# A change to a kernel

A Trainium2 kernel in raw Bass. Each change is traced through the code before it is run; then its result is given, and at the end why.

## The inputs

From the reference program:

~~~python
kernel_name = 'mk_early_fusion_embed_d1_tok_img2048_r4_3ef0eb'
~~~

The reference program's inputs, by name, type and shape:

~~~text
x: float32 [4, 128, 64, 2]
x_txt: int32 [4, 512]
L0_tok_log_dt: float32 [128, 2]
L0_tok_Lambda: float32 [64, 2]
L0_txt_emb_table: float32 [50257, 128]
L0_txt_conv_w: float32 [128, 128, 3]
L0_txt_conv_b: float32 [128]
L0_txt_spos0: float32 [128, 128]
L0_txt_spos1: float32 [128, 128]
L0_attn_q_weight: float32 [512, 512]
L0_attn_k_weight: float32 [512, 512]
L0_attn_v_weight: float32 [512, 512]
L0_attn_o_weight: float32 [512, 512]
L0_attn_q_bias: float32 [512]
L0_attn_k_bias: float32 [512]
L0_attn_v_bias: float32 [512]
L0_attn_o_bias: float32 [512]
L0_ffn_gate_w: float32 [8, 512]
L0_ffn_gate_b: float32 [8]
L0_ffn_w1: float32 [8, 1024, 512]
L0_ffn_b1: float32 [8, 1024]
L0_ffn_w2: float32 [8, 512, 512]
L0_ffn_b2: float32 [8, 512]
~~~

## The kernel

This version passes the check below. Parts that the changes do not touch are left out, as marked.

~~~python
from contextlib import ExitStack
import numpy as np
import concourse.bass as bass
from concourse import mybir
P = 128
F32 = mybir.dt.float32
BF16 = mybir.dt.bfloat16
I32 = mybir.dt.int32
U32 = mybir.dt.uint32
ALU = mybir.AluOpType
ACT = mybir.ActivationFunctionType
AX = mybir.AxisListType
B, H_SSM, N_SSM, L = 4, 128, 64, 512
D_EMB = 128
COMPS = 5
T = COMPS * P
TOK = B * T
TILES = TOK // P
HEADS, HD = 32, 16
CHUNK = 64
NCH = TOK // CHUNK
IT = L // P
EXP_N, TOPK = 8, 2
EPS_LN = 1e-5
MAGIC = 1.5 * 2.0 ** 23
QMAX = 7.0
STEPS_J, STEPS_I = 32, 16
TRIG = STEPS_J + 2 * STEPS_I
HALF_TURN = np.float32(0.4999998)
class Chain:
    def __init__(self, eng, sem):
        self.eng, self.sem, self.n = eng, sem, 0
    def __call__(self, ins):
        ins.then_inc(self.sem, 1)
        self.n += 1
        self.eng.wait_ge(self.sem, self.n)
def shape_constants():
    c = {}
    c["ident"] = np.eye(P, dtype=np.float32)
    depth = D_EMB // 2
    pos = np.arange(L, dtype=np.float32)[:, None]
    dep = (np.arange(depth, dtype=np.float32)[None, :] / np.float32(depth)).astype(np.float32)
    rates = (np.float32(1.0) / np.power(np.float32(10000.0), dep)).astype(np.float32)
    ang = (pos * rates).astype(np.float32)
    c["posenc"] = np.concatenate([np.sin(ang), np.cos(ang)], axis=-1).astype(np.float32)
    j = np.arange(STEPS_J, dtype=np.float32)
    i = STEPS_J * np.arange(STEPS_I, dtype=np.float32)
    tv = np.concatenate([j, i, i])
    sv = np.concatenate([np.full(STEPS_J, STEPS_J - 1.0), np.full(2 * STEPS_I, float(L - STEPS_J))])
    top = np.arange(P) < N_SSM
    turns = np.zeros((P, 3), np.float32)
    turns[top] = (0.25, 0.25, 0.5)
    turns[~top] = (0.0, 0.5, -0.25)
    c["ssm_steps"] = np.broadcast_to(np.stack([tv, sv]), (P, 2, TRIG)).astype(np.float32)
    quarter = np.broadcast_to(np.array([0.0, np.pi / 2, 0.0], np.float32), (P, 3))
    c["ssm_phase"] = np.stack([turns, turns * np.float32(2 * np.pi), turns + HALF_TURN, turns - HALF_TURN, quarter],
                              axis=1).astype(np.float32)
    half = (np.arange(NCH)[:, None] % 2 == (np.arange(P)[None, :] >= CHUNK)).astype(np.float32)
    own = (np.arange(NCH)[:, None] // 2 == np.arange(TILES)[None, :]).astype(np.float32)
# ... lines 60 to 66 stand in the diff
    return c
def early_fusion_kernel(nc, a, out):
    ctx = ExitStack()
    with ctx:
        def sb(name, shape, dt=F32, c=ctx):
            return c.enter_context(nc.sbuf_tensor(name, shape, dt))
        def dram(name, shape, dt=F32):
            return nc.dram_tensor(name, shape, dt, kind="Internal").ap()
        d_q = dram("d_q", (3, B * L, T), BF16)
        d_k = dram("d_k", (3, B * L, T), BF16)
        d_v = dram("d_v", (B * HEADS // 4, P, COMPS, 4 * 32))
        d_o = dram("d_o", (B * HEADS // 4, 4 * 32, T))
# ... lines 79 to 85 stand in the diff
        slot_row = sb("slot_row", [P, COLS], I32)
        slot_prob = sb("slot_prob", [P, COLS])
        ident = sb("ident", [P, P])
        identb = sb("identb", [P, P], BF16)
        ones = sb("ones", [P, P])
        hs = sb("hs", [P, TILES, L])
        wTq = [sb(f"wTq{n}", [P, IT, L], BF16) for n in range(4)]
        sw = sb("sw", [P, 4, IT])
        swrow = sb("swrow", [P, 2, L])
        mv = sb("mv", [P, TILES, 2])
        with nc.cleanup_on_exit():
            build_rows(nc, a, locals())
        project(nc, a, locals())
        shared = sb("shared", [P, 3 * IT * L])
        den = shared[:, 0:2 * IT * T].rearrange("p (n i t) -> p n i t", n=2, i=IT)
        w_first = shared[:].bitcast(BF16)
        s_w = [[ctx.enter_context(nc.semaphore(f"expert_weights{k}_in{c}")) for k in (1, 2)] for c in range(RING)]
        s_acc = ctx.enter_context(nc.semaphore("residual_out"))
        s_xg = [ctx.enter_context(nc.semaphore(f"rows_gathered{c}")) for c in range(RING)]
        xg = [wTq[c][:].rearrange("p i o -> p (i o)").rearrange("p (q x) -> p q x", q=UNIT // P) for c in range(RING)]
        def gather(pool, n):
            for q in range(tiles_in(n)):
                j = first_tile(n) + q
                pool.indirect_dma_start(xg[n % RING][:, q], None, d_x2, bass.IndirectOffsetOnAxis(slot_token[:, j:j + 1], 0)
                                        ).then_inc(s_xg[n % RING], 16)
        def load_expert(sp, n, w, free=lambda k: None):
            e = sp.value_load(unit_e[0:1, n:n + 1], min_val=0, max_val=EXP_N - 1)
            for k, at, end in ((0, 0, 2 * WPART), (1, 2 * WPART, 3 * WPART)):
                free(k)
                sp.dma_start(w[:, at:end], d_w[bass.ds(e, 1), :, at:end].rearrange("e p w -> p (e w)")
                             ).then_inc(s_w[n % RING][k], 16)
        middle = ctx.enter_context(ExitStack())
        xT4 = sb("xT4", [P, B, IT, T], c=middle)
        sums = sb("sums", [B * HEADS, T], c=middle)
# ... lines 120 to 136 left out
def build_rows(nc, a, g):
# ... lines 138 to 140 left out
    with ctx:
        def sb(name, shape, dt=F32):
            return ctx.enter_context(nc.sbuf_tensor(name, shape, dt))
        def sem(name):
            return nc.alloc_semaphore(name=name)
# ... lines 146 to 188 left out
        ring = sb("ring", [P, 2, 3, CH * TRIG])
# ... lines 190 to 212 left out
        def _(sp):
            sp.dma_start(ids[:], a["ids"]).then_inc(s_ids, 16)
            sp.dma_start(ldt[:], a["log_dtT"].rearrange("r h -> (r h)").partition_broadcast(P).rearrange(
# ... lines 216 to 236 left out
        def _(act):
            chain = Chain(act, c_act)
            def ssm_sines(q):
                X0, X1, X2 = tables(q)
                act.wait_ge(s_ang, q + 1)
                for n, cols in enumerate(BLOCKS):
                    act.activation(X2[:, :, cols], X1[:, :, cols], ACT.Sin, scale=-float(2 * np.pi),
# ... lines 244 to 275 left out
            for m in range(3):
                act.activation(tz[:, m], kz[:, m], ACT.Sin, scale=-float(2 * np.pi), bias=phase[:, 4, m:m + 1]
# ... lines 278 to 397 left out
        def _(dve):
# ... lines 399 to 443 left out
            chain(dve.tensor_scalar(z2[:, :, 1], z2[:, :, 0], float(L), None, ALU.mult))
            dve.memset(em[:, 1], 0.0).then_inc(s_z, 1)
            turn = float(1 / (2 * np.pi))
# ... lines 447 to 452 left out
            for m, ph in enumerate((0.0, 0.25, 0.0)):
                ins = dve.tensor_scalar(kz[:, m], kz[:, m], ph + float(HALF_TURN), ph - float(HALF_TURN), ALU.min, ALU.max)
# ... lines 455 to 506 left out
            for b in range(B):
                dve.scalar_tensor_tensor(emb[:, b * TT:(b + 1) * TT], emb[:, b * TT:(b + 1) * TT],
                                         float(np.sqrt(np.float32(D_EMB))), pe_t[:], ALU.mult, ALU.add).then_inc(s_x, 1)
# ... lines 510 to 556 left out
        def sb(name, shape, dt=F32):
            return ctx.enter_context(nc.sbuf_tensor(f"{name}{tag}", shape, dt))
# ... lines 559 to 627 left out
class GroupQuantizer:
    NB = T // CHUNK
    def __init__(self, nc, ctx, ident, ones, ps_t, ps_b, tag, batches):
        def sb(name, shape, dt=F32):
            return ctx.enter_context(nc.sbuf_tensor(f"{name}{tag}", shape, dt))
        def sem(name):
            return ctx.enter_context(nc.semaphore(f"{name}{tag}"))
# ... lines 635 to 663 left out
    def scales(self, dve, chain, k, ready):
# ... lines 665 to 684 left out
        chain(dve.tensor_scalar(bits(self.tp[:]), bits(self.tp[:]), -1.0, float(2 * UNITY), ALU.mult, ALU.add))
# ... lines 686 to 706 left out
def project(nc, a, g):
# ... lines 708 to 711 left out
    with ctx:
        def sb(name, shape, dt=F32):
            return ctx.enter_context(nc.sbuf_tensor(name, shape, dt))
        def sem(name):
            return ctx.enter_context(nc.semaphore(name))
# ... lines 717 to 758 left out
        def _(sp):
            for n, w in enumerate("qkv"):
                sp.dma_start(wTf[:, n], a[f"{w}_wT"].rearrange("(i p) o -> p i o", p=P)).then_inc(s_in, 16)
                sp.dma_start(bias[:, n], a[f"L0_attn_{w}_bias"].partition_broadcast(NCH)).then_inc(s_in, 16)
# ... lines 763 to 944 left out
def attend(nc, a, g):
# ... lines 946 to 949 left out
    GH = 4
    NG = B * HEADS // GH
    KT = T // P
    REST = T - 512
# ... lines 954 to 964 left out
    R = 4
# ... lines 966 to 968 left out
    with ctx:
        def sb(name, shape, dt=F32):
            return ctx.enter_context(nc.sbuf_tensor(name, shape, dt))
        def sem(name):
            return ctx.enter_context(nc.semaphore(name))
# ... lines 974 to 1008 left out
        def behind(bank, units, c, s):
            at = (R + c % R) * units + s
            return next(d for d in range(1, at) if bank(*divmod(at - d, units)) == bank(c, s))
# ... lines 1012 to 1079 left out
        def _(pe):
            def first_pass(i, c, slot, static=False, turn=TURN):
                u, n, d = c % R, M1 * num(i, c) + slot, behind(first_bank, M1, c, slot)
# ... lines 1083 to 1103 left out
            def second_pass(i, c, s, static=False):
                u, n, d = c % R, U2 * num(i, c) + s, behind(second_bank, U2, c, s)
# ... lines 1106 to 1119 left out
            def add_values(i, c, kt):
# ... lines 1121 to 1125 left out
                for at, n in PIECES:
                    for h in range(GH):
                        rows = slice(32 * h, 32 * h + 32)
                        col = 512 * h + at if at < 512 else 512 * GH + REST * h
                        mm = pe.matmul(pv[rows, at:at + n], vs[u][:, kt, rows], src[:, col:col + n],
# ... lines 1131 to 1204 left out
                act.copy(osb[u][:], pv[:, 0:T]).then_inc(s_oev, 1)
            def put_max(i, c, at=TURN):
                u = c % 2
                act.wait_ge(s_mfree, M1 * (num(i, c) + 1) + at + 1)
                act.dma_start(qs[c % R][MROW:MROW + 1].rearrange("p h (k t) -> p (h k) t", k=KT),
                              nmT[u][:]).then_inc(s_nm[u], 16)
            def group(i, c, first=False, put=TURN):
                for s in range(U2):
                    exps(i, c, s)
                    if s == CTX_AT and not first:
                        copy_context(i, c - 1)
                    if s == PUT_AT and put is not None:
                        put_max(i, c + 1, at=put)
            put_max(0, 0)
            group(0, 0, first=True)
            with act.Fori(0, NI - 1) as i:
                for c in range(1, R + 1):
                    group(i, c)
            for c in range(1, R):
                group(NI - 1, c, put=None if c + 1 == R else TURN if c + 2 < R else 0)
            copy_context(NI - 1, R - 1)
UNIT = 256
RING = 3
WPART = 2 * IT * L
COLS = (TOK * TOPK - EXP_N) // P + EXP_N
SINGLES = EXP_N + 1
DOUBLES = (COLS - SINGLES) // 2
UNITS = DOUBLES + SINGLES
PER_RING = COLS // SINGLES
def tiles_in(n):
    return 1 if n % RING == RING - 1 else 2
def tiles_before(i, c=0):
    return PER_RING * i + 2 * c
# ... lines 1238 to 1251 stand in the diff
    load_expert, w_first, d_acc, s_acc = g["load_expert"], g["w_first"], g["d_acc"], g["s_acc"]
    d_bias, gather = g["d_bias"], g["gather"]
    s_ctx, s_sumin, s_rs, s_rout = g["s_ctx"], g["s_sumin"], g["s_rs"], g["s_rout"]
    load_context, load_inverses = g["load_context"], g["load_inverses"]
    LATE = slice(EARLY * HEADS, B * HEADS)
    unit_e, slot_token, slot_row, slot_prob = g["unit_e"], g["slot_token"], g["slot_row"], g["slot_prob"]
    NB = Quantizer.NB
    ctx = ExitStack()
    with ctx:
        def sb(name, shape, dt=F32):
            return ctx.enter_context(nc.sbuf_tensor(name, shape, dt))
        def sem(name):
            return ctx.enter_context(nc.semaphore(name))
        qF = sb("qF4", [P, 2, IT, T], BF16)
        wTo = sb("wTo", [P, IT, L])
        bias = sb("bias_o", [NB, L])
        Bt = sb("Bt_o", [NB, 2, L])
        gw = sb("gw", [P, IT, EXP_N])
        gbias = sb("gbias", [P, EXP_N])
        no8_row = sb("no8_row", [P, EXP_N])
        tri, lane_no = (sums[:, n * P:(n + 1) * P] for n in range(2))
        unit_no = sb("unit_no", [1, UNITS])
# ... lines 1274 to 1280 stand in the diff
        xn = sb("xn4", [P, COMPS, L])
        xb = sb("xb4", [P, 2, COMPS, 2, L], BF16)
        x2T = sb("x2T", [P, 2, IT, P])
        bst = sb("bst4", [P, COMPS, 6])
        mv = sb("mv4", [P, TILES, 2])
        sd = sb("sd4", [P, TILES])
        lg, M1, M2, wk, wk2 = (sb(n, [P, TILES, EXP_N]) for n in ("lg", "M1", "M2", "wk", "wk2"))
        m1, m2, ix = (sb(n, [P, TILES]) for n in ("m1", "m2", "ix"))
        e8 = [sb(f"e8_{n}", [P, EXP_N]) for n in range(5)]
        share8, incl8 = (sb(n, [P, 2, EXP_N]) for n in ("share8", "incl8"))
        ends8 = sb("ends8", [P, 2, EXP_N])
        loose = sb("loose", [P, 1])
        idf, empty = (x[:].rearrange("p t e -> p (t e)")[:, 0:COLS] for x in (M1, M2))
        prest = wk[:].rearrange("p t e -> p (t e)")[:, 0:TOPK * TILES]
        slf, slc = sb("slf", [P, 2, TILES]), sb("slc", [P, 2, TILES])
        NS = 5
        cmp = sb("cmp", [1, UNITS, 2 * EXP_N])
        ue, ub = sb("ue", [1, UNITS]), sb("ub", [1, UNITS])
        PAIRS = TOPK * TILES
        bits = xT[:].rearrange("p b i t -> p (b i t)").bitcast(BF16)
        lane_is = bits[:, 0:PAIRS * P].rearrange("p (n l) -> p n l", n=PAIRS)
        col_is = bits[:, PAIRS * P:PAIRS * (P + NS * COLS)].rearrange("p (n s c) -> p n s c", n=PAIRS, s=NS)
        ps = ctx.enter_context(nc.psum_tensor("p4", [P, 8, 512], F32))
        quant = Quantizer(nc, ctx, ident, ones, ps[:, 6], ps[:, 6, P:], "_ctx")
        s_unit = sem("unit_experts_ready")
        s_in, s_rin = sem("o_inputs_in"), sem("router_inputs_in")
        c_dve = sem("p4_dve_chain")
        s_q, s_bmm, s_bt, s_omm, s_o, s_h2 = (sem(n) for n in (
            "ctx_quantized", "o_bias_products", "o_bias_rows", "o_products", "o_rows", "residual_added"))
        s_bout, s_badd = ([sem(f"{n}{u}") for u in range(2)] for n in ("o_bias_out", "o_bias_added"))
        s_var, s_std, s_xn, s_turn, s_x2T, s_lg = (sem(n) for n in (
            "variances4", "deviations4", "normed4", "turned4", "normed_turned4", "logits"))
        s_x2 = [sem(f"normed_out{n}") for n in range(2)]
        s_xh, s_xl = sem("normed_hi"), sem("normed_lo")
        s_m, s_rank, s_d, s_e, s_place, s_token = (sem(n) for n in (
            "choices", "ranks", "logit_gap", "gap_exp", "places_ready", "tokens_of_slots"))
        s_tok = sem("slot_tokens_ready")
        block = ctx.enter_context(nc.Block())
        ORDER = [("q", 0), ("q", 1), ("o", 0), ("q", 2), ("n", 0), ("o", 1), ("q", 3), ("n", 1), ("o", 2), ("n", 2),
                 ("o", 3), ("n", 3)]
        @block.sync
        def _(sp):
            heads = d_o.rearrange("g (h r) t -> (g h) r t", r=32)
            for dst, src in ((wTo[:], a["o_wT"].rearrange("(i p) o -> p i o", p=P)),
                             (bias[:], a["L0_attn_o_bias"].partition_broadcast(NB))):
                sp.dma_start(dst, src).then_inc(s_in, 16)
            sp.dma_start(sums[LATE], heads[LATE, HD]).then_inc(s_sumin, 16)
            load_context(sp, B - 1)
            sp.wait_ge(s_rs, 2)
            sp.dma_start(d_sum[LATE], sums[LATE]).then_inc(s_rout, 16)
            sp.wait_ge(s_rout, 32)
            def put_bias(b):
                sp.wait_ge(s_bt, b + 1)
                sp.dma_start(d_bias[b].rearrange("c h l -> (c h) l"), Bt[:, b % 2]).then_inc(s_bout[b % 2], 16)
            put_bias(0)
            for b in range(2, B):
                sp.wait_ge(s_q, b - 1)
                load_inverses(sp, b)
                put_bias(b - 1)
            for dst, src in ((gw[:], a["gate_wT"].rearrange("(i p) e -> p i e", p=P)),
                             (gbias[:], a["L0_ffn_gate_b"].partition_broadcast(P)),
# ... lines 1342 to 1347 stand in the diff
            for b in range(B):
                if b == 0:
                    put_bias(B - 1)
                sp.wait_ge(s_xl, COMPS * (b + 1))
                sp.dma_start(d_x2[b * T:(b + 1) * T].rearrange("(c p) l -> p c l", p=P),
                             xb[:, b % 2].rearrange("p c s l -> p c (s l)")).then_inc(s_x2[b % 2], 16)
                sp.dma_start(d_acc[b * T:(b + 1) * T].rearrange("(c p) l -> p c l", p=P),
                             hs[:, b * COMPS:(b + 1) * COMPS]).then_inc(s_acc, 16)
            sp.wait_ge(s_unit, 1)
            load_expert(sp, 0, w_first)
            for n in range(2):
                sp.wait_ge(s_x2[n], 8 * B)
        @block.gpsimd
        def _(pool):
            for what, b in ORDER:
                if what == "q":
                    quant.gpsimd(pool, b, xT[:, b])
                    pool.wait_ge(s_bout[b % 2], 16 * (b // 2 + 1))
                    for half in range(2):
                        pool.dma_start(hs[half * CHUNK:(half + 1) * CHUNK, b * COMPS:(b + 1) * COMPS],
                                       d_bias[b, :, half].partition_broadcast(CHUNK), accum_op=ALU.add
                                       ).then_inc(s_badd[b % 2], 16)
                elif what == "n":
                    for r in range(b * COMPS, (b + 1) * COMPS):
                        pool.wait_ge(s_xh, r + 1)
                        pool.tensor_tensor(xb[:, b % 2, r % COMPS, 1], xn[:, r % COMPS], xb[:, b % 2, r % COMPS, 0],
                                           ALU.subtract).then_inc(s_xl, 1)
            for n in range(2):
                pool.wait_ge(s_x2[n], 8 * B)
            pool.wait_ge(s_tok, 1)
            for n in range(RING):
                gather(pool, n)
        @block.scalar
        def _(act):
# ... lines 1382 to 1398 left out
        def _(pe):
# ... lines 1400 to 1405 left out
                    mm = pe.matmul(ps[:, r % 2], qF[:, b % 2, i, c * P:(c + 1) * P], wTq[3][:, i],
                                   start=i == 0, stop=i == IT - 1)
                mm.then_inc(s_omm, 1)
            def turn(r):
                pe.wait_ge(s_xn, r + 1)
                if r >= 2:
                    pe.wait_ge(s_x2T, r - 1)
                for i in range(IT):
                    mm = pe.transpose(ps[:, 4 + r % 2, i * P:(i + 1) * P],
                                      xn[:, r % COMPS, i * P:(i + 1) * P], ident[:])
                mm.then_inc(s_turn, 1)
            def logits(r):
                pe.wait_ge(s_x2T, r + 1)
                for i in range(IT):
                    mm = pe.matmul(ps[:, 7, r * EXP_N:(r + 1) * EXP_N], x2T[:, r % 2, i], gw[:, i],
                                   start=i == 0, stop=i == IT - 1)
                mm.then_inc(s_lg, 1)
            lag = 3
            for what, b, *part in (("q", 0), ("q", 1), ("o", 0), ("q", 2), ("o", 1), ("n", 0, 0, lag), ("q", 3),
                                   ("n", 0, lag, COMPS), ("o", 2), ("n", 1, 0, COMPS), ("o", 3), ("n", 2, 0, COMPS),
                                   ("n", 3, 0, COMPS)):
                if what == "q":
                    if b >= 1:
                        pe.wait_ge(s_bt, b)
                    quant.tensor(pe, b)
                    if b == 0:
                        pe.wait_ge(s_in, 32)
                    pe.wait_ge(quant.tmb_copied, b + 1)
                    for i in range(IT):
                        mm = pe.matmul(ps[0:NB, 6], quant.cb[:, i, b], wTo[:, i], start=i == 0, stop=i == IT - 1)
                    mm.then_inc(s_bmm, 1)
                elif what == "o":
                    for c in range(COMPS):
                        row(b * COMPS + c)
# ... lines 1440 to 1446 stand in the diff
                            logits(r - 1)
                    logits(end - 1)
            pe.wait_ge(s_m, 1)
            pe.matmul(ps[:, 0, 0:TILES * EXP_N], tri, wk2[:].rearrange("p t e -> p (t e)"), start=True, stop=True)
            pe.matmul(ps[:, 1, 0:TILES * EXP_N], ones[:], wk2[:].rearrange("p t e -> p (t e)"), start=True, stop=True
                      ).then_inc(s_rank, 1)
            for k, cols in enumerate((slice(0, 2), slice(2, NS))):
                pe.wait_ge(s_place, k + 1)
                for n in range(PAIRS):
                    mm = pe.matmul(ps[:, 2 + k, 0:(cols.stop - cols.start) * COLS], lane_is[:, n],
                                   col_is[:, n, cols].rearrange("p s c -> p (s c)"), start=n == 0, stop=n == PAIRS - 1)
                mm.then_inc(s_token, 1)
        @block.vector
        def _(dve):
            chain = Chain(dve, c_dve)
            for what, b in ORDER:
                tiles = slice(b * COMPS, (b + 1) * COMPS)
                if (what, b) == ("q", 1):
                    dve.wait_ge(s_sumin, 32)
                    dve.reciprocal(sums[LATE], sums[LATE]).then_inc(s_rs, 1)
                if what == "q":
                    dve.wait_ge(s_ctx[b], 16 * 2 * IT)
                    if b >= 2:
                        dve.wait_ge(s_omm, COMPS * (b - 1))
                    chain(dve.tensor_tensor(xT[:, b], xT[:, b], den[:, b % 2], ALU.mult))
                    quant.vector(dve, chain, b, xT[:, b], qF[:, b % 2], s_q)
                    if b >= 2:
                        dve.wait_ge(s_bout[b % 2], 16 * (b // 2))
                    dve.wait_ge(s_bmm, b + 1)
                    dve.tensor_tensor(Bt[:, b % 2], ps[0:NB, 6], bias[:], ALU.add).then_inc(s_bt, 1)
                elif what == "o":
                    for half in range(2):
                        rows = slice(half * CHUNK, (half + 1) * CHUNK)
# ... lines 1480 to 1548 left out
            chain(dve.tensor_scalar(loose[:], ends8[:, 0, EXP_N - 1:EXP_N], float(2 * DOUBLES), None, ALU.max))
            chain(dve.tensor_scalar(ends8[:, 1], incl8[:, 1], loose[:], None, ALU.add))
            chain(dve.tensor_tensor(cmp[:], unit_no[:].unsqueeze(2).broadcast_to([1, UNITS, 2 * EXP_N]),
                                    ends8[0:1].rearrange("p a e -> p (a e)").unsqueeze(1).broadcast_to(
                                        [1, UNITS, 2 * EXP_N]), ALU.is_ge))
            chain(dve.tensor_reduce(ue[:], cmp[:], AX.X, ALU.add))
            chain(dve.tensor_scalar(ub[:], ue[:], float(EXP_N), -float(EXP_N), ALU.is_ge, ALU.mult))
            chain(dve.tensor_tensor(ue[:], ue[:], ub[:], ALU.add))
            dve.tensor_scalar(unit_e[:], ue[:], float(EXP_N - 1), None, ALU.min).then_inc(s_unit, 1)
            chain(dve.tensor_scalar(limit, incl8[:, 0], float(UNIT), None, ALU.mult))
            chain(dve.scalar_tensor_tensor(first, pairs8, -float(UNIT), limit, ALU.mult, ALU.add))
            chain(dve.tensor_tensor(odd_from, ends8[:, 1], odd8, ALU.subtract))
            chain(dve.scalar_tensor_tensor(jump, odd_from, float(P), limit, ALU.mult, ALU.subtract))
            chain(dve.tensor_tensor(nxt[:, 1:], cur[:, 0:TILES - 1], first.unsqueeze(1).broadcast_to([P, TILES - 1, EXP_N]), ALU.add))
            chain(dve.tensor_copy(nxt[:, 0], first))
            chain(dve.tensor_tensor(nxt[:], nxt[:], ps[:, 0, 0:TILES * EXP_N].rearrange("p (t e) -> p t e", e=EXP_N), ALU.add))
            chain(dve.tensor_tensor(cur[:], nxt[:], limit.unsqueeze(1).broadcast_to([P, TILES, EXP_N]), ALU.is_ge))
            chain(dve.tensor_tensor(cur[:], cur[:], jump.unsqueeze(1).broadcast_to([P, TILES, EXP_N]), ALU.mult))
            chain(dve.tensor_tensor(nxt[:], nxt[:], cur[:], ALU.add))
            for k, sel_m in enumerate((M1, M2)):
                chain(dve.tensor_tensor(cur[:], sel_m[:], nxt[:], ALU.mult))
                chain(dve.tensor_reduce(slf[:, k], cur[:], AX.X, ALU.add))
            chain(dve.tensor_scalar(slc[:], slf[:], 1.0 / P, -0.5 + 0.5 / P, ALU.mult, ALU.add))
            chain(dve.tensor_scalar(slc[:], slc[:], MAGIC, MAGIC, ALU.add, ALU.subtract))
            chain(dve.scalar_tensor_tensor(slf[:], slc[:], -float(P), slf[:], ALU.mult, ALU.add))
            pairs_col = slc[:].rearrange("p k t -> p (k t)").unsqueeze(2)
            one_hot = col_is[:, :, NS - 1]
            chain(dve.tensor_tensor(one_hot, col_no[:].unsqueeze(1).broadcast_to([P, PAIRS, COLS]),
                                    pairs_col.broadcast_to([P, PAIRS, COLS]), ALU.is_equal))
            for k in range(TOPK):
                tiles = slice(k * TILES, (k + 1) * TILES)
                chain(dve.tensor_tensor(col_is[:, tiles, 0], one_hot[:, tiles],
                                        tile_no[:].unsqueeze(2).broadcast_to([P, TILES, COLS]), ALU.mult))
            chain(dve.tensor_scalar(col_is[:, :, 1], one_hot, my_lane[:], None, ALU.mult))
            dve.tensor_tensor(lane_is, lane_no.unsqueeze(1).broadcast_to([P, PAIRS, P]),
                              slf[:].rearrange("p k t -> p (k t)").unsqueeze(2).broadcast_to([P, PAIRS, P]),
                              ALU.is_equal).then_inc(s_place, 1)
            def weighted(n):
                return dve.tensor_tensor(col_is[:, :, 2 + n], one_hot,
# ... lines 1588 to 1594 stand in the diff
            chain(dve.scalar_tensor_tensor(idf, found[:, 0], float(P), idf, ALU.mult, ALU.add))
# ... lines 1596 to 1602 stand in the diff
            chain(dve.tensor_tensor(slot_prob[:], slot_prob[:], shares[:, 1], ALU.add))
            chain(dve.tensor_tensor(slot_prob[:], slot_prob[:], shares[:, 2], ALU.add))
def experts(nc, a, g):
    identb, unit_e, slot_row, slot_prob = (g[n] for n in ("identb", "unit_e", "slot_row", "slot_prob"))
    d_acc, w_first, s_w, s_acc, load_expert, s_xg, xg, gather = (g[n] for n in (
        "d_acc", "w_first", "s_w", "s_acc", "load_expert", "s_xg", "xg", "gather"))
    rows_out = g["out"].rearrange("b t l -> (b t) l")
    Q = UNIT // P
    NU = UNITS
    ctx = ExitStack()
    with ctx:
        def sb(name, shape, dt=F32):
            return ctx.enter_context(nc.sbuf_tensor(name, shape, dt))
        def sem(name):
            return ctx.enter_context(nc.semaphore(name))
        w_flat = [w_first] + [sb(f"w{c}", [P, 3 * WPART], BF16)[:] for c in range(1, RING)]
        w = [x.rearrange("p (k s i o) -> p k s i o", k=3, s=2, i=IT) for x in w_flat]
        b1 = [sb(f"b1_{c}", [P, 2, IT]) for c in range(RING)]
        b1s = [sb(f"b1s{c}", [P, 2, IT]) for c in range(RING)]
        b2 = [sb(f"b2_{c}", [P, L]) for c in range(RING)]
        b2p = [sb(f"b2p{q}", [P, L]) for q in range(Q)]
        x = [sb(f"x{c}", [P, IT, 2, UNIT], BF16) for c in range(RING)]
        sg = [sb(f"sg{n}", [P, UNIT]) for n in range(2)]
        yf = [sb(f"yf{n}", [P, UNIT]) for n in range(2)]
        y = [sb(f"y{c}", [P, IT, 2, UNIT], BF16) for c in range(RING)]
        OUTS = 2 * Q
# ... lines 1629 to 1634 stand in the diff
        s_tx, s_xa, s_xd = sem("rows_turned"), sem("rows_copied_scalar"), sem("rows_copied_vector")
# ... lines 1636 to 1642 stand in the diff
        def _(sp):
            def load_weights(n):
                def free(k):
                    if n >= RING and k == 0:
                        sp.wait_ge(s_g1, IT * (n - RING + 1))
                    if n >= RING and k == 1:
                        sp.wait_ge(s_g2, first_tile(n - RING + 1))
                load_expert(sp, n, w_flat[n % RING], free=free)
            def load_biases(n):
                c = n % RING
                e = sp.value_load(unit_e[0:1, n:n + 1], min_val=0, max_val=EXP_N - 1)
                if n >= RING:
                    sp.wait_ge(s_yo, first_tile(n - RING + 1))
                sp.dma_start(b1[c][:], a["b1P"][bass.ds(e, 1)].rearrange("e p (s o) -> p (e s) o", s=2)).then_inc(s_b[c], 16)
                sp.dma_start(b2[c][:], a["L0_ffn_b2"][bass.ds(e, 1)].rearrange("e o -> (e o)").partition_broadcast(P)
                             ).then_inc(s_b[c], 16)
            load_biases(0)
# ... lines 1660 to 1666 stand in the diff
            sp.wait_ge(s_out, 16 * 4)
        @block.gpsimd
        def _(pool):
            pool.wait_ge(s_acc, 16 * B)
            pool.wait_ge(s_tx, first_tile(1))
            gather(pool, RING)
            for n in range(NU):
                if n + RING + 1 < NU:
                    pool.wait_ge(s_tx, first_tile(n + 2))
                    gather(pool, n + RING + 1)
# ... lines 1677 to 1686 stand in the diff
                return RING * i + c
            def turn(i, c):
                pe.wait_ge(s_xg[c % RING], 16 * tiles_in(c) * (i + c // RING + 1))
                for q in range(tiles_in(c)):
                    for s in range(2):
                        for t in range(IT):
                            mm = pe.transpose(turned[q][:, t, s], xg[c % RING][:, q, s * L + t * P:s * L + (t + 1) * P], identb[:])
                    mm.then_inc(s_tx, 1)
            def unit(i, c, first=False, last=False):
                n, rows, tiles = num(i, c), rows_in(c), range(tiles_in(c))
                pe.wait_ge(s_xa, n + 1)
                if tiles_in(c) == 2:
                    pe.wait_ge(s_xd, (RING - 1) * i + c + 1)
                pe.wait_ge(s_w[c][0], 16 * (i + 1))
                for o in range(IT):
                    if not first:
                        pe.wait_ge(s_yf, IT * (n - 1) + o + 1)
                    for k in range(2):
                        out = ps[:, 2 + o, k * UNIT:k * UNIT + rows]
                        cols = slice(o * P, (o + 1) * P)
                        for t in range(IT):
                            for m, (ws, xs) in enumerate(PRODUCTS):
                                mm = pe.matmul(out, w[c][:, k, ws, t, cols], x[c][:, t, xs, 0:rows], start=t == 0 and m == 0,
                                               stop=t == IT - 1 and m == 2)
                    mm.then_inc(s_g1, 1)
                if not last:
                    turn(i, c + 1)
                pe.wait_ge(s_w[c][1], 16 * (i + 1))
                def second(q, inner):
                    for t in inner:
                        if q == 0:
                            pe.wait_ge(s_yl, IT * n + t + 1)
                        for m, (ws, ys) in enumerate(PRODUCTS):
                            mm = pe.matmul(ps[:, 6 + q], y[c][:, t, ys, q * P:(q + 1) * P], w[c][:, 2, ws, t],
                                           start=t == 0 and m == 0, stop=t == IT - 1 and m == 2)
                    if IT - 1 in inner:
                        mm.then_inc(s_g2, 1)
                for q in tiles:
                    if not first:
                        pe.wait_ge(s_yo, tiles_before(i, c) - tiles_in(c - 1) + min(q + 1, tiles_in(c - 1)))
                    second(q, range(IT - 1))
                for q in tiles:
                    second(q, range(IT - 1, IT))
            turn(0, 0)
            for c in range(RING):
                unit(0, c, first=c == 0)
            with pe.Fori(1, NU // RING) as i:
                for c in range(RING):
                    unit(i, c)
            for n in range(NU // RING * RING, NU):
                unit(NU // RING, n % RING, last=n == NU - 1)
        @block.scalar
        def _(act):
            def copy_rows(n):
                act.wait_ge(s_tx, first_tile(n) + 1)
                act.copy(x[n % RING][:, :, :, 0:P], turned[0]).then_inc(s_xa, 1)
            copy_rows(0)
            for n in range(NU):
                c, rows = n % RING, rows_in(n)
                act.wait_ge(s_bs, 2 * (n + 1))
                for o in range(IT):
                    act.wait_ge(s_g1, IT * n + o + 1)
                    act.activation(sg[o % 2][:, 0:rows], ps[:, 2 + o, 0:rows], ACT.Sigmoid, scale=1.702,
                                   bias=b1s[c][:, 0, o:o + 1]).then_inc(s_sg, 1)
                    act.wait_ge(s_yf, IT * n + o + 1)
                    if o == 0 and n >= RING:
                        act.wait_ge(s_g2, first_tile(n - RING + 1))
                    act.copy(y[c][:, o, 0, 0:rows], yf[o % 2][:, 0:rows]).then_inc(s_yh, 1)
                if n + 1 < NU:
                    copy_rows(n + 1)
                act.wait_ge(s_b[c], 32 * (n // RING + 1))
                for q in range(tiles_in(n)):
                    j = first_tile(n) + q
# ... lines 1760 to 1766 stand in the diff
        @block.vector
        def _(dve):
            def copy_rows(n):
                if tiles_in(n) == 1:
                    return
                dve.wait_ge(s_tx, first_tile(n) + 2)
                dve.tensor_copy(x[n % RING][:, :, :, P:2 * P], turned[1]).then_inc(s_xd, 1)
            copy_rows(0)
            for n in range(NU):
                c, rows = n % RING, rows_in(n)
                dve.wait_ge(s_b[c], 32 * (n // RING + 1))
                dve.tensor_scalar(b1s[c][:, 0], b1[c][:, 0], 1.702, None, ALU.mult).then_inc(s_bs, 1)
                dve.tensor_scalar(b1s[c][:, 1], b1[c][:, 1], 1.0, None, ALU.add).then_inc(s_bs, 1)
                dve.wait_ge(s_bs, 2 * (n + 1))
                for o in range(IT):
                    gate, lin = (ps[:, 2 + o, k * UNIT:k * UNIT + rows] for k in range(2))
                    gated, made = sg[o % 2][:, 0:rows], yf[o % 2][:, 0:rows]
                    dve.wait_ge(s_sg, IT * n + o + 1)
                    dve.scalar_tensor_tensor(gated, gate, b1[c][:, 0, o:o + 1], gated, ALU.add, ALU.mult).then_inc(s_u, 1)
                    dve.wait_ge(s_u, IT * n + o + 1)
                    dve.scalar_tensor_tensor(made, lin, b1s[c][:, 1, o:o + 1], gated, ALU.add, ALU.mult).then_inc(s_yf, 1)
                    dve.wait_ge(s_yh, IT * n + o + 1)
                    dve.tensor_tensor(y[c][:, o, 1, 0:rows], made, y[c][:, o, 0, 0:rows], ALU.subtract).then_inc(s_yl, 1)
                if n + 1 < NU:
                    copy_rows(n + 1)
                for q in range(tiles_in(n)):
                    j = first_tile(n) + q
# ... lines 1794 to 1800 stand in the diff
def kernel(**inputs):
    import concourse.bacc as _bacc
    from concourse.bass_utils import run_bass_kernel_spmd as _run
    nc = _bacc.Bacc("TRN2", target_bir_lowering=False, num_devices=1)
    arrays, aps = lay_out(inputs), {}
    for name, arr in arrays.items():
        aps[name] = nc.dram_tensor("in_" + name, arr.shape, mybir.dt.from_np(arr.dtype), kind="ExternalInput").ap()
    out = nc.dram_tensor("out", _OUT, F32, kind="ExternalOutput").ap()
    early_fusion_kernel(nc, aps, out)
    return _run(nc, [{"in_" + n: v for n, v in arrays.items()}], core_ids=[0]).results[0]["out"]
def lay_out(inputs):
    use = ["L0_tok_Lambda", "L0_txt_emb_table", "L0_txt_conv_b", "L0_txt_spos0", "L0_txt_spos1"]
    use += [f"L0_attn_{w}_weight" for w in "qkvo"] + [f"L0_attn_{w}_bias" for w in "qkvo"]
    use += ["L0_ffn_gate_b", "L0_ffn_b2"]
    put = {n: np.ascontiguousarray(inputs[n]) for n in use}
    put["ids"] = np.ascontiguousarray(np.asarray(inputs["x_txt"]).reshape(-1, P).T)
    put["log_dtT"] = np.ascontiguousarray(np.asarray(inputs["L0_tok_log_dt"]).T)
    put["xT"] = np.ascontiguousarray(np.asarray(inputs["x"]).transpose(3, 2, 0, 1))
    put["conv_wT"] = np.ascontiguousarray(np.asarray(inputs["L0_txt_conv_w"]).transpose(2, 1, 0))
    for w in "qk":
        for n in (f"L0_attn_{w}_weight", f"L0_attn_{w}_bias"):
            x = np.asarray(inputs[n])
            put[n] = np.ascontiguousarray(x.reshape(HEADS // 4, 4, HD, -1).swapaxes(1, 2)).reshape(x.shape)
    for w in "qkvo":
        put[f"{w}_wT"] = np.ascontiguousarray(put[f"L0_attn_{w}_weight"].T)
    put["gate_wT"] = np.ascontiguousarray(np.asarray(inputs["L0_ffn_gate_w"]).T)
    w1 = np.asarray(inputs["L0_ffn_w1"]).reshape(EXP_N, L, 2, L)
    put["w1T"] = np.ascontiguousarray(w1.transpose(0, 2, 3, 1))
    put["w2T"] = np.ascontiguousarray(np.asarray(inputs["L0_ffn_w2"]).transpose(0, 2, 1))
    b1 = np.asarray(inputs["L0_ffn_b1"]).reshape(EXP_N, IT, P, 2)
    put["b1P"] = np.ascontiguousarray(b1.transpose(0, 2, 3, 1)).reshape(EXP_N, P, 2 * IT)
    return put | shape_constants()
~~~

## The check

Each version is built for the chip and then run in the instruction-level simulator with its race detector on. The run must end, and the outputs must be finite and agree with the reference within bounds. A version can fail by a data race, a semaphore race, a deadlock, NaN or inf, wrong values, a read of memory that it has not written, or a refusal by the build. The simulator fills memory that was never written with NaN and refuses most reads of bytes that still belong to an earlier tile.

## Change 1, to the kernel above

~~~diff
--- before.py
+++ after.py
@@ -60,7 +60,7 @@
     c["tilesel"] = (half[:, None, :] * own[:, :, None]).astype(np.float32)
     c["batchsel"] = np.ascontiguousarray(c["tilesel"][:T // CHUNK, :COMPS])
     c["expert_no"] = np.arange(EXP_N, dtype=np.float32) - EXP_N
-    c["unit_no"], c["col_no"] = places()
+    c["unit_no"], c["col_no"], c["col_spare"] = places()
     c["lane_no"] = np.arange(P, dtype=np.float32)
     c["tile_no"] = np.arange(TILES, dtype=np.float32) + 1
     c["tri"] = (np.arange(P)[:, None] < np.arange(P)[None, :]).astype(np.float32)
@@ -79,7 +79,7 @@
         d_x2 = dram("d_x2", (TOK, 2 * L), BF16)
         d_sum = dram("d_sum", (B * HEADS, T))
         d_w = dram("d_w", (EXP_N, P, 3 * WPART), BF16)
-        d_acc = dram("d_acc", (TOK + P, L))
+        d_acc = dram("d_acc", (TOK + UNIT, L))
         d_bias = dram("d_bias", (B, COMPS, 2, L))
         unit_e = sb("unit_e", [1, UNITS], I32)
         slot_token = sb("slot_token", [P, COLS], I32)
@@ -1238,14 +1238,15 @@
 def first_tile(n):
     return tiles_before(n // RING, n % RING)
 def places():
-    unit, col = [], []
+    unit, col, spare = [], [], []
     pairs, ones = 0, 2 * DOUBLES
     for n in range(UNITS):
         at = pairs if tiles_in(n) == 2 else ones
         unit.append(at)
         col.extend(range(at, at + tiles_in(n)))
+        spare.extend(TOK + P + P * q for q in range(tiles_in(n)))
         pairs, ones = (at + 2, ones) if tiles_in(n) == 2 else (pairs, at + 1)
-    return np.array(unit, np.float32), np.array(col, np.float32)
+    return tuple(np.array(x, np.float32) for x in (unit, col, spare))
 def route(nc, a, g):
     ident, ones, hs, wTq, swrow = (g[n] for n in ("ident", "ones", "hs", "wTq", "swrow"))
     d_o, d_x2, d_sum, xT, den, sums = (g[n] for n in ("d_o", "d_x2", "d_sum", "xT4", "den", "sums"))
@@ -1274,7 +1275,8 @@
         col_no = sb("col_no", [P, COLS])
         tile_no = sb("tile_no", [P, TILES])
         my_lane = sb("my_lane", [P, 1])
-        no_row = sb("no_row", [P, 1])
+        no_row = sb("no_row", [P, COLS])
+        col_spare = sb("col_spare", [P, COLS])
         prob = sb("prob", [P, TOPK * TILES])
         pparts = sb("pparts", [P, 3, TOPK * TILES], BF16)
         ot = sb("ot", [P, COMPS, L])
@@ -1342,6 +1344,7 @@
                              (no8_row[:], a["expert_no"].partition_broadcast(P)), (tri, a["tri"]),
                              (unit_no[:], a["unit_no"].unsqueeze(0)), (lane_no, a["lane_no"].partition_broadcast(P)),
                              (col_no[:], a["col_no"].partition_broadcast(P)),
+                             (col_spare[:], a["col_spare"].partition_broadcast(P)),
                              (tile_no[:], a["tile_no"].partition_broadcast(P)),
                              (my_lane[:], a["lane_no"].rearrange("(p o) -> p o", o=1))):
                 sp.dma_start(dst, src).then_inc(s_rin, 16)
@@ -1440,7 +1443,7 @@
                 else:
                     first, end = (b * COMPS + c for c in part)
                     if first == 0:
-                        pe.wait_ge(s_rin, 144)
+                        pe.wait_ge(s_rin, 160)
                     for r in range(first, end):
                         turn(r)
                         if r > first:
@@ -1588,7 +1591,7 @@
                                          pparts[:, n].unsqueeze(2).broadcast_to([P, PAIRS, COLS]), ALU.mult)
             chain(weighted(0))
             chain(weighted(1))
-            chain(dve.tensor_scalar(no_row[:], my_lane[:], float(TOK + P), None, ALU.add))
+            chain(dve.tensor_scalar(no_row[:], col_spare[:], my_lane[:], None, ALU.add))
             dve.wait_ge(s_token, 1)
             found = ps[:, 2, 0:2 * COLS].rearrange("p (s c) -> p s c", s=2)
             chain(dve.tensor_scalar(idf, found[:, 1], -float(P), None, ALU.add))
@@ -1596,7 +1599,8 @@
             dve.tensor_scalar(slot_token[:], idf, 0.0, None, ALU.max).then_inc(s_tok, 1)
             weighted(2).then_inc(s_place, 1)
             chain(dve.tensor_scalar(empty, found[:, 0], 0.0, None, ALU.is_equal))
-            chain(dve.scalar_tensor_tensor(slot_row[:], empty, no_row[:], idf, ALU.mult, ALU.add))
+            chain(dve.tensor_tensor(empty, empty, no_row[:], ALU.mult))
+            chain(dve.tensor_tensor(slot_row[:], empty, idf, ALU.add))
             dve.wait_ge(s_token, 2)
             shares = ps[:, 3, 0:3 * COLS].rearrange("p (s c) -> p s c", s=3)
             chain(dve.tensor_copy(slot_prob[:], shares[:, 0]))
@@ -1629,6 +1633,9 @@
         yo = [sb(f"yo{n}", [P, L]) for n in range(OUTS)]
         ps = ctx.enter_context(nc.psum_tensor("p5", [P, 8, 512], F32))
         turned = [ps[:, q].bitcast(BF16).rearrange("p (s t r) -> p t s r", s=2, t=IT) for q in range(Q)]
+        def added(j):
+            n = next(u for u in range(NU) if first_tile(u + 1) > j)
+            return (s_sc[0], 16 * (n + 1)) if j == first_tile(n) else (s_sc[1], 16 * (first_tile(n + 1) - n - 1))
         def rows_in(n):
             return P * tiles_in(n)
         s_b = [sem(f"expert_biases_in{c}") for c in range(RING)]
@@ -1636,7 +1643,8 @@
         s_g1, s_sg, s_u, s_yf, s_yh, s_yl = (sem(n) for n in (
             "first_products", "gates", "gated", "activated", "activated_hi", "activated_lo"))
         s_bs, s_b2p = sem("biases_prepared"), sem("second_bias_weighted")
-        s_g2, s_yo, s_sc, s_out = (sem(n) for n in ("second_products", "rows_ready", "rows_added", "out_written"))
+        s_g2, s_yo, s_out = (sem(n) for n in ("second_products", "rows_ready", "out_written"))
+        s_sc = [sem(f"rows_added{q}") for q in range(Q)]
         block = ctx.enter_context(nc.Block())
         PRODUCTS = ((0, 0), (0, 1), (1, 0))
         @block.sync
@@ -1660,7 +1668,8 @@
             for n in range(1, NU):
                 load_weights(n)
                 load_biases(n)
-            sp.wait_ge(s_sc, 16 * COLS)
+            for j in (first_tile(NU - 1), first_tile(NU - 2) + 1 if tiles_in(NU - 2) == 2 else first_tile(NU - 3) + 1):
+                sp.wait_ge(*added(j))
             for h in range(0, 4, 2):
                 rows = slice(h * TOK // 4, (h + 1) * TOK // 4)
                 sp.dma_start(rows_out[rows], d_acc[rows]).then_inc(s_out, 16)
@@ -1677,10 +1686,11 @@
                 for q in range(tiles_in(n)):
                     j = first_tile(n) + q
                     pool.wait_ge(s_yo, j + 1)
-                    if j >= 1:
-                        pool.wait_ge(s_sc, 16 * j)
+                    if n >= 1 and q == 0:
+                        for behind in range(first_tile(n - 1), j):
+                            pool.wait_ge(*added(behind))
                     pool.indirect_dma_start(d_acc, bass.IndirectOffsetOnAxis(slot_row[:, j:j + 1], 0), yo[j % OUTS][:], None,
-                                            compute_op=ALU.add).then_inc(s_sc, 16)
+                                            compute_op=ALU.add).then_inc(s_sc[q], 16)
         @block.tensor
         def _(pe):
             def num(i, c):
@@ -1760,7 +1770,8 @@
                     if n >= 1:
                         act.wait_ge(s_yo, first_tile(n - 1) + min(q + 1, tiles_in(n - 1)))
                     act.activation(b2p[q][:], b2[c][:], ACT.Copy, scale=slot_prob[:, j:j + 1]).then_inc(s_b2p, 1)
-            act.wait_ge(s_sc, 16 * COLS)
+            for j in (first_tile(NU - 1), first_tile(NU - 2) + 1 if tiles_in(NU - 2) == 2 else first_tile(NU - 3) + 1):
+                act.wait_ge(*added(j))
             for h in range(1, 4, 2):
                 rows = slice(h * TOK // 4, (h + 1) * TOK // 4)
                 act.dma_start(rows_out[rows], d_acc[rows]).then_inc(s_out, 16)
@@ -1794,7 +1805,7 @@
                     dve.wait_ge(s_g2, j + 1)
                     dve.wait_ge(s_b2p, j + 1)
                     if j >= OUTS:
-                        dve.wait_ge(s_sc, 16 * (j - OUTS + 1))
+                        dve.wait_ge(*added(j - OUTS))
                     dve.scalar_tensor_tensor(yo[j % OUTS][:], ps[:, 6 + q], slot_prob[:, j:j + 1], b2p[q][:], ALU.mult,
                                              ALU.add).then_inc(s_yo, 1)
 _OUT = (B, T, L)
~~~

### Trace

1. Hunks in order.
- `shape_constants`: adds `col_spare`, a third array from `places()`.
- `d_acc`: grows from TOK+P to TOK+UNIT rows.
- `places`: appends `TOK + P + P * q` per tile.
- `route` buffers: `no_row` becomes [P, COLS]; `col_spare` is new in SBUF.
- sp loads: one more load on `s_rin`; PE waits 160 in place of 144.
- DVE: `no_row` from `col_spare`; `slot_row` by two tensor_tensor ops.
- `experts`: `added(j)`; `s_sc` becomes two semaphores, one per q.
- sp and act ends: two `added` waits replace `s_sc >= 16 * COLS`.
- Pool: waits only at q == 0, on the previous unit's tiles.
- DVE: `yo` reuse waits on `added(j - OUTS)`.

2. Constants. TOK = 4·640 = 2560 and TILES = 20. COLS = (5120−8)//128 + 8 = 39 + 8 = 47. SINGLES = 9, DOUBLES = 19, UNITS = 28, PER_RING = 5. `tiles_in(n)` is 1 for n%3 == 2, so the singles are n = 2, 5, …, 26. Unit 27 has 27%3 = 0 and holds two tiles. first_tile: 0→0, 1→2, 2→4, 3→5, 25→42, 26→44, 27→45, 28→47.

3. Constant loading. Does `col_spare` exist under its key? `put | shape_constants()` carries it into `arrays`, and `kernel` makes `in_col_spare` with 47 values, matching [P, COLS]. The loads on `s_rin` are gw, gbias, no8_row, tri, unit_no, lane_no, col_no, col_spare, tile_no and my_lane: ten, hence 160. DVE reads `col_spare` late, after results of PE logits that follow this wait. The added SBUF is under 400 bytes per partition, and no total can be formed.

4. Spare row arithmetic. For an empty slot both found values are 0, so `idf` = −128 + 0 = −128, and `no_row` = 2560 + 128 + 128q + lane. Their sum is 2560 + 128q + lane: 2560..2687 for q = 0, 2688..2815 for q = 1. `d_acc` has 2816 rows, so every row is inside. For a filled slot `empty` is 0 and the row is `idf`. All values are exact in fp32. `tensor_scalar` with `my_lane[:]` is a legal [P,1] pointer scalar, and both new tensor_tensor ops read SBUF only; the first is chained before the second.

5. Are the new spare rows initialised? The printed writes of `d_acc` cover only rows below 2560, in `route`. Whether any omitted line fills the spare rows cannot be told from the text, and no finding is put on it. Those rows are never copied to `out`.

6. `added`. j = 0: (s_sc[0], 16). j = 1: n = 0, 16·(2−0−1) = 16 on s_sc[1]. j = 3: n = 1, 16·(4−1−1) = 32. j = 4: s_sc[0], 48. j = 6: n = 3, 16·(7−3−1) = 48 on s_sc[1]. These equal the cumulative increments of `s_sc[q]`, since each unit increments s_sc[0] once and each double s_sc[1] once.

7. Pool trips. Unit 0 issues j = 0 and 1 with no scatter wait. Unit 1 at q = 0 waits for j = 0 and 1, then issues 2 and 3. Unit 2 waits for 2 and 3, then issues 4. Unit 3 waits for 4, then issues 5 and 6; j = 3 was already waited on at unit 2. So at most one DMA per semaphore is in flight, and no partial count of one stands in for another. The Trainium skill's DMA page warns that an accumulating DMA loses data beside another access to the same bytes. Can j = 0 and j = 1 name one row? A unit belongs to one expert through `unit_e`, a token chooses an expert once, and the spare rows now differ by q. Actual rows are disjoint in a pair; different units are separated by the waits.

8. DVE `yo`. At j = 4 it waits for added(0); at j = 5, added(1); at j = 46, added(42) = s_sc[0] ≥ 16·26. `yo[j % 4]` is therefore read out before being overwritten. This producer wait is complete.

9. End of sp and act. The tuple's first element is first_tile(NU−1) = 45. The second: tiles_in(26) is 1, so the else arm gives first_tile(25) + 1 = 43. added(45) = (s_sc[0], 16·28 = 448). added(43): n = 25, (s_sc[1], 16·(44−25−1) = 288). The full total on s_sc[1] is 19·16 = 304, reached only when j = 46 finishes. The old line required all 47 scatters. Does anything else cover j = 46?

10. Candidates. j = 46 is q = 1 of unit 27, issued by Pool after `wait_ge(s_yo, 47)`, with no wait of Pool upon j = 45 and no later unit that would wait on it. Completion of j = 45 says nothing of j = 46, since the DMA page states that DMAs on one engine or queue are not ordered by completion and that only the full semaphore count is. sp and act then start `dma_start(rows_out[rows], d_acc[rows])` over rows 0..2559. The `s_out` wait that sp makes afterwards covers the copies, not the scatter.

11. Could the scatter touch only spare rows? Tile 46 carries logical column 37, the second half of the nineteenth pair. `loose` takes the maximum of the end of pairs and 38, so pair columns fill all 38 whenever the experts' pair tiles reach 38. With 5120 choices over eight experts (about 640 each, five or six tiles), that is ordinary: four of six tiles and four of five give 40. Column 37 then holds real tokens, whose rows the final copies read. If the routing leaves column 37 empty, the actual bytes would not meet; the drawn inputs are not shown.

12. Weighing. The riskiest intended access, two scatters in flight within a unit, closes on disjoint rows. The final copy has no order against scatter j = 46: the wait stops at 288 where 304 is needed. The expected first failure is an unordered read of `d_acc` against its accumulate, with a wrong sum as the value-side consequence. A pass would need column 37 empty and a row-exact detector.

Verdict before the run: it fails with a data race (chance of passing: 6 in 100).

### Result

The version failed with a data race.

~~~text
RaceCondition: Single-core race (core 0)
READ(d_acc) without proper synchronization with prior op WRITE(d_acc) that updates rows_added1 to 304, but this READ only waited on rows_added1 >= 288. Both are SDMA packets (numbered per (queue, engine) ring, over the whole run, in the order their producers registered them): prior is packet #165 on SWDGE queue 0 (qPoolDynamic) engine 1; current is packets on HWDGE queue of Activation (qActDynamicHW) engines 0,1,2,3,4,5,6,7,8,9,10,11,12,13,14,15 (#32 on engine 0): different DMA queues, and nothing but a waited semaphore orders packets across queues. Remedy: wait the earlier DMA's semaphore bef [cut]
Prior Instruction I-9266 :  PL DMACopy out=[dt.float32@d_acc_set:[[512, 2816], [1, 512]]] in=[dt.float32@yo2_set:[[512, 128], [1, 512]], dt.int32@slot_row_set+46:[[47, 128], [1, 1]], R[Pool_last_index_9264]] queue=qPoolDynamic mode=Copy oob_is_err=True cce_op=AluOpType.add single_packet=False ant_dge_precooked=False  update:S[rows_added1]+=16
Current Instruction I-11038 : ACT DMACopy wait:S[rows_added1]>=288 out=[dt.float32@out_set+327680:[[10240, 32], [1, 10240]]] in=[dt.float32@d_acc_set+327680:[[10240, 32], [1, 10240]]] queue=qActDynamicHW mode=Copy oob_is_err=True cce_op=AluOpType.bypass single_packet=False ant_dge_precooked=False  update:S[out_written]+=16
~~~

## Trying a fix

Step 9 found this: the message's `rows_added1 >= 288` is `added(43)`, and its prior write to 304 is the scatter of tile 46, column `slot_row+46`. Both final waits, on sp and act, must name the last q = 1 tile; Pool's and DVE's waits lack the slip.

~~~diff
--- before.py
+++ after.py
@@ -1669,5 +1669,5 @@
                 load_weights(n)
                 load_biases(n)
-            for j in (first_tile(NU - 1), first_tile(NU - 2) + 1 if tiles_in(NU - 2) == 2 else first_tile(NU - 3) + 1):
+            for j in (first_tile(NU - 1), max(first_tile(n) + 1 for n in range(NU) if tiles_in(n) == 2)):
                 sp.wait_ge(*added(j))
             for h in range(0, 4, 2):
@@ -1771,5 +1771,5 @@
                         act.wait_ge(s_yo, first_tile(n - 1) + min(q + 1, tiles_in(n - 1)))
                     act.activation(b2p[q][:], b2[c][:], ACT.Copy, scale=slot_prob[:, j:j + 1]).then_inc(s_b2p, 1)
-            for j in (first_tile(NU - 1), first_tile(NU - 2) + 1 if tiles_in(NU - 2) == 2 else first_tile(NU - 3) + 1):
+            for j in (first_tile(NU - 1), max(first_tile(n) + 1 for n in range(NU) if tiles_in(n) == 2)):
                 act.wait_ge(*added(j))
             for h in range(1, 4, 2):
~~~

The maximum is `first_tile(27) + 1` = 46, so `added(46)` asks for 16 * (47 - 27 - 1) = 304, the full count of nineteen doubles; `s_sc[0]` is asked for 448, all 28 units. No scatter is then left in flight, and neither count exceeds its increments, so no deadlock arises. The remaining risk is a later fault that the message hid, such as wrong values; the failing read came after every scatter had been issued, which makes that small. Chance of passing: 93 in 100.

The patched version passed the check.

The pass confirms that the two closing waits, at 448 and 304, leave no race that the check reports and no deadlock; the patched version was not run on a chip. The patch cures the fault on both engines and gives up no part of the change: the pairs of scatters in flight stay. The `sp` and `act` hunks were not run apart, so the run proves neither alone. The printed code shows no other place to mend.

## Why change 1 failed

The deciding rule is in the Trainium skill's DMA page: a DMA that reads what an earlier DMA wrote has to be issued behind a wait for the earlier one's full completion count.

The starting kernel was protected by `wait_ge(s_sc, 16 * COLS)` on both `sp` and `act`, counting all 47 scatters.

A chip could copy rows lacking the last addition, wherever column 37 holds real tokens.

The trace in hindsight. Steps 9 and 10 decided it, and they hold. Step 3's order for DVE's read of `col_spare` and step 11's account of column 37 rest partly on left-out lines. The patched version's pass shows that the check raises nothing over the spare rows of step 5; whether a left-out line fills them, and whether column 37 holds tokens, stays open.

To carry over. When one completion count is split into several semaphores, recompute each one's final value and check that the closing wait reaches it, unless something else already orders those last writes before what reads them. Here no later unit waits for the last unit's tiles.
